# A change to a kernel

A Trainium2 kernel in raw Bass. Each change is traced through the code before it is run; then its result is given, and at the end why.

## The inputs

From the reference program:

~~~python
kernel_name = 'mk_lm_tower_d2_tok_ids1024_r4_96d724'
~~~

The reference program's inputs, by name, type and shape:

~~~text
x: int32 [2, 1024]
L0_tok_W: float32 [256, 50257]
L0_attn_Wq: float32 [256, 256]
L0_attn_Wk: float32 [256, 256]
L0_attn_Wv: float32 [256, 256]
L0_attn_Wo: float32 [256, 256]
L0_ffn_W_up: float32 [64, 1024]
L0_ffn_A_up: float32 [64, 64, 32]
L0_ffn_B_up: float32 [64, 64, 32]
L0_ffn_scale_up: float32 [1]
L0_ffn_bias_up: float32 [4096]
L0_ffn_W_down: float32 [64, 4096]
L0_ffn_A_down: float32 [64, 32, 64]
L0_ffn_B_down: float32 [64, 32, 64]
L0_ffn_scale_down: float32 [1]
L0_ffn_bias_down: float32 [1024]
L1_attn_Wq: float32 [256, 256]
L1_attn_Wk: float32 [256, 256]
L1_attn_Wv: float32 [256, 256]
L1_attn_Wo: float32 [256, 256]
L1_ffn_g_info: float32 [12, 2, 256]
L1_ffn_W_qkv: float32 [256, 768]
L1_ffn_W_proj: float32 [256, 256]
L1_ffn_b_proj: float32 [256]
~~~

## The kernel

This version passes the check below. Parts that the changes do not touch are left out, as marked.

~~~python
from contextlib import ExitStack
import concourse.bass as bass
from concourse import mybir
F32 = mybir.dt.float32
BF16 = mybir.dt.bfloat16
I32 = mybir.dt.int32
U32 = mybir.dt.uint32
ALU = mybir.AluOpType
ACT = mybir.ActivationFunctionType
AX = mybir.AxisListType
P = 128
BATCH, SEQ, D = 2, 1024, 256
HEADS, HD = 16, 16
TOK = BATCH * SEQ
NT = TOK // P
TPB = SEQ // P
QK = 2 * D
COMPS = 6
KS = COMPS * HD
REG = 5
NEG = -1e30
SCALE = HD ** -0.5
# ... lines 23 to 31 left out
C_ID, C_MASK, C_MASKT, C_COS, C_SIN, C_REG, C_TOKM = 0, 128, 256, 384, 512, 640, 656
C_ONES, C_W = 688, 816
def scope(nc, ctx):
    def sb(name, shape, dt):
        return ctx.enter_context(nc.sbuf_tensor(name, shape, dt))
    def ps(name, shape, dt=F32):
        return ctx.enter_context(nc.psum_tensor(name, shape, dt))
    def sem(name):
        return ctx.enter_context(nc.semaphore(name))
    return sb, ps, sem
def part(i, n):
    return slice(i * n, (i + 1) * n) if isinstance(i, int) else bass.ds(i * n, n)
def at(i, n):
    return slice(i, i + n) if isinstance(i, int) else bass.ds(i, n)
def recycle(nc):
    ids = sorted(nc.released_uncleared_semaphores)
    start = 0
    for i in range(1, len(ids) + 1):
        if i == len(ids) or ids[i] != ids[i - 1] + 1:
# ... lines 51 to 57 stand in the diff
        block = ctx.enter_context(nc.Block())
        @block.sync
        def _(sp):
            sp.dma_start(ids[:, :], ids_dram).then_inc(ids_in, 16)
            sp.dma_start(const[:, :], const_dram).then_inc(const_in, 16)
# ... lines 63 to 72 stand in the diff
            for t in range(NT):
                nc.gpsimd.indirect_dma_start(
                    out=h[:, t * D:(t + 1) * D], out_offset=None, in_=table,
                    in_offset=bass.IndirectOffsetOnAxis(ap=ids[:, t:t + 1], axis=0)).then_inc(rows_in, 16)
            pool.wait_ge(rows_in, 16 * NT)
def statistics(nc, h, mean, rstd, name):
    with ExitStack() as ctx:
        sb, ps, sem = scope(nc, ctx)
# ... lines 81 to 86 left out
        block = ctx.enter_context(nc.Block())
# ... lines 88 to 109 left out
        def _(act):
            act.wait_ge(var_done, 1)
            nc.scalar.activation(root[:, :], ve[:, :], ACT.Sqrt).then_inc(root_done, 1)
def project(nc, h, mean, rstd, const, identb, w_qk_dram, w_v_dram, QT, KT, V, rope, name, gauge=None):
    with ExitStack() as ctx:
        sb, ps, sem = scope(nc, ctx)
# ... lines 116 to 120 left out
        cross = sb(f"{name}_cross", [P, QK], F32)
        rest = sb(f"{name}_rest", [P, QK], F32)
# ... lines 123 to 128 stand in the diff
        st_ps = [ps(f"{name}_st_ps{j}", [P, 8 * P], BF16) for j in range(4)]
        w_in, xn_ready, xT_turned, xT_ready = sem("w_in"), sem("xn_ready"), sem("xT_turned"), sem("xT_ready")
        qkv_ready, v_used = sem("qkv_ready"), sem("v_used")
        turn_part, rot_ready, hi_ready, rest_ready, mid_ready = (
            sem("turn_part"), sem("rot_ready"), sem("hi_ready"), sem("rest_ready"), sem("mid_ready"))
# ... lines 134 to 140 stand in the diff
            gq, gdot, gnorm = gauge
            gtmp = sb(f"{name}_gtmp", [P, D], F32)
        block = ctx.enter_context(nc.Block())
        @block.sync
# ... lines 145 to 151 stand in the diff
                pe.wait_ge(xn_ready, t + 1)
                for c in range(2):
                    mm = pe.transpose(xT_ps[:, c * P:(c + 1) * P], xn[0][:, c * P:(c + 1) * P], ident)
                mm.then_inc(xT_turned, 1)
            def products(t):
# ... lines 157 to 164 left out
            def turn_stack(t):
# ... lines 166 to 169 left out
                for j in range(4):
                    for g in range(8):
                        mm = pe.transpose(st_ps[j][0:KS, g * P:(g + 1) * P],
                                          stack[:, j // 2, (j % 2) * 8 + g, :], identb[:, :])
                    mm.then_inc(stack_turned, 1)
# ... lines 175 to 184 stand in the diff
            def norm(t):
                dve.wait_ge(xT_turned, t)
                nc.vector.tensor_scalar(xn[0][:, :], h[:, part(t, D)], mean[:, part(t, 1)],
                                        rstd[:, part(t, 1)], ALU.subtract, ALU.mult).then_inc(xn_ready, 1)
            def rotate(t, t_in_batch):
# ... lines 190 to 196 stand in the diff
                    q4 = qk_ps[:, :].rearrange("p (g i c) -> p g i c", i=HD // 2, c=2)
                    c4 = cross[:, :].rearrange("p (g i c) -> p g i c", i=HD // 2, c=2)
                    for c in range(2):
                        sin = const[:, at(t_in_batch * HD + C_SIN, HD)].rearrange(
                            "p (i c) -> p i c", c=2)[:, :, c].unsqueeze(1).broadcast_to([P, 2 * HEADS, HD // 2])
                        nc.vector.tensor_tensor(c4[:, :, :, c], q4[:, :, :, 1 - c], sin, ALU.mult).then_inc(turn_part, 1)
# ... lines 203 to 209 stand in the diff
                    dve.wait_ge(gauged, 4 * t + 1)
                    nc.vector.tensor_reduce(gnorm[:, part(t, HEADS)],
                                            gtmp[:, :].rearrange("p (g d) -> p g d", d=HD), AX.X, ALU.add).then_inc(gauged, 1)
                    dve.wait_ge(gauged, 4 * t + 2)
# ... lines 214 to 218 left out
            def assemble(t):
# ... lines 220 to 231 left out
            def copy_out(t):
                for j in range(2):
# ... lines 234 to 251 stand in the diff
            def copy_x(t):
# ... lines 253 to 261 stand in the diff
                act.wait_ge(rest_ready, t + 1)
                act.wait_ge(low_ready, 2 * t)
                nc.scalar.copy(mid[:, :], rest[:, :]).then_inc(mid_ready, 1)
            def copy_out(t):
                for j in range(2):
# ... lines 267 to 285 stand in the diff
                s5 = stack[:, :, :, :].rearrange("p a g (c d) -> p a g c d", d=HD)
                r4 = rest[:, :].rearrange("p (a g d) -> p a g d", a=2, d=HD)
# ... lines 288 to 302 stand in the diff
        mxp = sb(f"{name}_mxp", [P, 2, TPB], F32)
        mx = sb(f"{name}_mx", [P, TPB], F32)
        negm = sb(f"{name}_negm", [P, TPB, KE], BF16)
        oT = sb(f"{name}_oT", [P, 2 * P], F32)
# ... lines 307 to 338 stand in the diff
            m3 = M[rows, (b * TPB + t0) * HEADS * P:(b * TPB + t0 + n) * HEADS * P].rearrange(
                "p (t x) -> p t x", t=n)
# ... lines 341 to 382 stand in the diff
                    diag = causal and q0 == kb
                    mm = pe.matmul(wide[w][:, col:col + tiles * P].rearrange("p (t x) -> p t x", t=tiles),
# ... lines 385 to 388 left out
                mm.then_inc(scores_ready[w], 1)
            def values(b, r, kb):
                w, n = kb % 2, num(b, r)
                if kb == 0:
# ... lines 393 to 472 stand in the diff
                nc.vector.tensor_scalar(negm[:, :, KM], mx[:, :], -1.0, None, ALU.mult).then_inc(hi_set, 1)
# ... lines 474 to 502 stand in the diff
            nc.vector.memset(vst[:, :, :], 0.0).then_inc(consts_set, 1)
            dve.wait_ge(consts_set, 4)
            nc.vector.memset(vst[:, :, HD:HD + 1], 1.0).then_inc(ones_set, 1)
            run = per_head(dve, head)
            for b in range(BATCH):
                if extra is not None:
# ... lines 509 to 568 stand in the diff
        w = sb(f"{name}_w", [P, 2, D], F32)
        stage = [sb(f"{name}_stage{i}", [P, D], F32) for i in range(2)]
# ... lines 571 to 584 left out
        ident = const[:, C_ID:C_ID + P]
        block = ctx.enter_context(nc.Block())
# ... lines 587 to 600 left out
        def _(pool):
            with pool.Fori(0, NT // 2) as s:
                for i in range(2):
                    pool.wait_ge(turned[i], s)
                    nc.gpsimd.tensor_copy(stage[i][:, :], ctx_in[:, at(s * 2 * D + i * D, D)]).then_inc(staged[i], 1)
# ... lines 606 to 625 left out
        def _(act):
            with act.Fori(0, NT // 2) as s:
                for i in range(2):
                    act.wait_ge(turned[i], s + 1)
                    act.wait_ge(y_ready[i], s)
                    nc.scalar.copy(cT[i][:, :], cT_ps[i][:, :]).then_inc(cT_ready[i], 1)
        @block.vector
        def _(dve):
            with dve.Fori(0, NT // 2) as s:
                for i in range(2):
                    dve.wait_ge(y_ready[i], s + 1)
                    hs = h[:, at(s * 2 * D + i * D, D)]
# ... lines 638 to 652 stand in the diff
    nc.vector.tensor_tensor(tmp, tmp, x, ALU.mult).then_inc(done, 1)
    dve.wait_ge(done, base + 2)
    nc.vector.tensor_tensor(tmp, tmp, root, ALU.add).then_inc(done, 1)
    dve.wait_ge(done, base + 3)
    nc.vector.tensor_scalar(root, tmp, 0.5, None, ALU.mult).then_inc(done, 1)
    dve.wait_ge(done, base + 4)
def gauge_vector(nc, gq, g_dram):
    with ExitStack() as ctx:
        sb, ps, sem = scope(nc, ctx)
# ... lines 662 to 665 left out
        g_in, step, n2_ready, root_ready = sem("g_in"), sem("step"), sem("n2_ready"), sem("root_ready")
        block = ctx.enter_context(nc.Block())
        @block.sync
        def _(sp):
            sp.dma_start(gq[:, :], g_dram[0, 0:1, :].broadcast_to([P, D])).then_inc(g_in, 16)
            sp.wait_ge(g_in, 16)
# ... lines 672 to 687 left out
        def _(act):
            act.wait_ge(n2_ready, 1)
            nc.scalar.activation(root[:, :], n2[:, :], ACT.Sqrt).then_inc(root_ready, 1)
def group_tokens(nc, const, identb, gdot, gnorm, QT, KT, QX, pen):
    with ExitStack() as ctx:
        sb, ps, sem = scope(nc, ctx)
        NTH = NT * HEADS
        KM, KE = KS + 2, KS + 4
# ... lines 696 to 705 left out
        rows = sb("gt_rows", [P, 2, NT, KE], BF16)
# ... lines 707 to 713 left out
        step, root_ready, ends_ready, ends_all, flags_ready = (
            sem("step"), sem("root_ready"), sem("ends_ready"), sem("ends_all"), sem("flags_ready"))
# ... lines 716 to 719 left out
        block = ctx.enter_context(nc.Block())
        @block.scalar
        def _(act):
            nc.scalar.activation(root[:, :], gnorm[:, :], ACT.Sqrt).then_inc(root_ready, 1)
            for i in range(4):
                act.wait_ge(rows_turned, i + 1)
                nc.scalar.copy(rowT[KS:KS + 2, i // 2, (i % 2) * TPB * P:(i % 2 + 1) * TPB * P],
                               row_ps[i][KS:KS + 2, :]).then_inc(rowT_ready, 1)
# ... lines 728 to 784 left out
        def _(pool):
            pool.wait_ge(ends_ready, 1)
            nc.gpsimd.partition_all_reduce(endall[:, :], end1[:, :], P, bass.bass_isa.ReduceOp.max).then_inc(ends_all, 1)
# ... lines 788 to 829 left out
        sb, ps, sem = scope(nc, ctx)
        step = sem("step")
        block = ctx.enter_context(nc.Block())
# ... lines 833 to 840 left out
def mixture(nc, h, mean, rstd, const, T, x_scr, y_scr):
    with ExitStack() as ctx:
        sb, ps, sem = scope(nc, ctx)
# ... lines 844 to 855 left out
        X = sb("X", [D1, P * D1], F32)
# ... lines 857 to 876 left out
        ident = const[:, C_ID:C_ID + P]
        ones = const[:, C_ONES:C_ONES + F1]
# ... lines 879 to 889 left out
        with ExitStack() as part1:
            def sb1(name, shape, dt):
                return part1.enter_context(nc.sbuf_tensor(name, shape, dt))
            def ps1(name, shape, dt=F32):
                return part1.enter_context(nc.psum_tensor(name, shape, dt))
            def sem1(name):
                return part1.enter_context(nc.semaphore(name))
# ... lines 897 to 961 left out
        step, diag_ready, spread, offset_ready, gap_ready, gap_exp = (
            sem("step"), sem("diag_ready"), sem("spread"), sem("offset_ready"), sem("gap_ready"), sem("gap_exp"))
# ... lines 964 to 972 left out
        block = ctx.enter_context(nc.Block())
# ... lines 974 to 1159 left out
        sb, ps, sem = scope(nc, ctx)
        y = sb("am_y", [P, NT * D], F32)
        y_in, added, stored = [sem(f"y_in{c}") for c in range(4)], sem("added"), sem("stored")
        block = ctx.enter_context(nc.Block())
# ... lines 1164 to 1176 left out
        def _(dve):
            for c in range(4):
                dve.wait_ge(y_in[c], 16)
                hs = h[:, part(c, 4 * D)]
                nc.vector.tensor_tensor(hs, hs, y[:, part(c, 4 * D)], ALU.add).then_inc(added, 1)
            dve.wait_ge(added, 4)
def tower(nc, T, out, upto=99):
    with ExitStack() as ctx:
        def sb(name, shape, dt):
            return ctx.enter_context(nc.sbuf_tensor(name, shape, dt))
        h = sb("h", [P, NT * D], F32)
        const = sb("const_sb", [P, C_W], F32)
        identb = sb("identb", [P, P], BF16)
        ids = sb("ids_sb", [P, NT], I32)
        mean = sb("mean", [P, NT], F32)
        rstd = sb("rstd", [P, NT], F32)
        rows_in = ctx.enter_context(nc.semaphore("rows_in"))
        x_scr = nc.dram_tensor("x_scr", (TOK, D), F32, kind="Internal").ap()
        y_scr = nc.dram_tensor("y_scr", (TOK, D), F32, kind="Internal").ap()
        def attention(n, grouped=False, out_dram=None):
            with ExitStack() as layer:
                def lsb(name, shape, dt):
                    return layer.enter_context(nc.sbuf_tensor(f"L{n}_{name}", shape, dt))
                QT = lsb("QT", [KS + 4, NT * HEADS * P], BF16)
# ... lines 1201 to 1209 stand in the diff
                    QX = lsb("QX", [KS + 4, BATCH * HEADS * REG], BF16)
# ... lines 1211 to 1220 left out
                    extra = (QX, CX, pen)
                else:
                    statistics(nc, h, mean, rstd, f"L{n}s")
                    project(nc, h, mean, rstd, const, identb, T[f"L{n}_Wqk"], T[f"L{n}_Wv"], QT, KT, V, True, f"L{n}p")
                C = lsb("C", [P, NT * D], F32)
                attend(nc, const, identb, QT, KT, V, C, not grouped, f"L{n}a", extra)
                if grouped:
                    merge_registers(nc, C, CX)
                project_out(nc, h, C, const, T[f"L{n}_Wo"], f"L{n}o", T["L2_bias"] if grouped else None, out_dram)
        attention(0, out_dram=out if upto == 1 else None)
        if upto == 1:
# ... lines 1232 to 1243 left out
INPUTS = {
# ... lines 1245 to 1262 left out
    for base, table in ((C_COS, cos), (C_SIN, sin)):
# ... lines 1264 to 1299 left out
    T = {n: nc.dram_tensor(n, shape, dt, kind="ExternalInput").ap() for n, (shape, dt) in INPUTS.items()}
# ... lines 1301 to 1304 left out
~~~

## The check

Each version is built for the chip and then run in the instruction-level simulator with its race detector on. The run must end, and the outputs must be finite and agree with the reference within bounds. A version can fail by a data race, a semaphore race, a deadlock, NaN or inf, wrong values, a read of memory that it has not written, or a refusal by the build. The simulator fills memory that was never written with NaN and refuses most reads of bytes that still belong to an earlier tile.

## Change 1, to the kernel above

~~~diff
--- before.py
+++ after.py
@@ -51,7 +51,7 @@
             nc.sync.sem_clear(range(ids[start], ids[i - 1] + 1))
             start = i
     nc.all_engine_barrier()
-def embed(nc, h, const, identb, KT, ids, rows_in, ids_dram, table, const_dram):
+def embed(nc, h, const, identb, ids, rows_in, ids_dram, table, const_dram):
     with ExitStack() as ctx:
         sb, ps, sem = scope(nc, ctx)
         ids_in, const_in, made = sem("ids_in"), sem("const_in"), sem("made")
@@ -63,10 +63,9 @@
             sp.wait_ge(const_in, 16)
         @block.vector
         def _(dve):
-            nc.vector.memset(KT[KS:KS + 4, :], 1.0).then_inc(made, 1)
             dve.wait_ge(const_in, 16)
             nc.vector.tensor_copy(identb[:, :], const[:, C_ID:C_ID + P]).then_inc(made, 1)
-            dve.wait_ge(made, 2)
+            dve.wait_ge(made, 1)
         @block.gpsimd
         def _(pool):
             pool.wait_ge(ids_in, 16)
@@ -123,6 +122,7 @@
         hi = sb(f"{name}_hi", [P, QK], BF16)
         mid = sb(f"{name}_mid", [P, QK], BF16)
         stack = sb(f"{name}_stack", [P, 2, HEADS, KS], BF16)
+        ones = sb(f"{name}_ones", [4, HEADS * P], BF16)
         xT_ps = ps(f"{name}_xT_ps", [P, D])
         qk_ps = ps(f"{name}_qk_ps", [P, QK])
         v_ps = ps(f"{name}_v_ps", [P, D])
@@ -134,7 +134,7 @@
         low_ready, stack_part, stack_turned, bank_used = (
             sem("low_ready"), sem("stack_part"), sem("stack_turned"), sem("bank_used"))
         bank_used_act = sem("bank_used_act")
-        gauged = sem("gauged")
+        gauged, ones_made, ones_spread = sem("gauged"), sem("ones_made"), sem("ones_spread")
         ident = const[:, C_ID:C_ID + P]
         t3 = turned[:, :].rearrange("p (g i c) -> p g i c", g=2 * HEADS, c=2)
         if gauge is not None:
@@ -145,7 +145,11 @@
         def _(sp):
             sp.dma_start(wqk[:, :, :], w_qk_dram.rearrange("(c p) n -> p c n", p=P)).then_inc(w_in, 16)
             sp.dma_start(wv[:, :, :], w_v_dram.rearrange("(c p) n -> p c n", p=P)).then_inc(w_in, 16)
+            sp.wait_ge(ones_made, 1)
+            sp.dma_start(KT[KS:KS + 4, :].rearrange("p (t x) -> p t x", t=NT),
+                         ones[:, :].unsqueeze(1).broadcast_to([4, NT, HEADS * P])).then_inc(ones_spread, 16)
             sp.wait_ge(w_in, 32)
+            sp.wait_ge(ones_spread, 16)
         @block.tensor
         def _(pe):
             def turn_x(t):
@@ -175,10 +179,16 @@
             pe.wait_ge(w_in, 32)
             turn_x(0)
             products(0)
-            with pe.Fori(1, NT) as t:
-                turn_x(t)
+            turn_x(1)
+            products(1)
+            turn_x(2)
+            turn_stack(0)
+            with pe.Fori(2, NT - 1) as t:
+                products(t)
+                turn_x(t + 1)
                 turn_stack(t - 1)
-                products(t)
+            products(NT - 1)
+            turn_stack(NT - 2)
             turn_stack(NT - 1)
         @block.vector
         def _(dve):
@@ -190,7 +200,7 @@
                 dve.wait_ge(qkv_ready, t + 1)
                 if rope:
                     cos = const[:, at(t_in_batch * HD + C_COS, HD)].unsqueeze(1).broadcast_to([P, 2 * HEADS, HD])
-                    dve.wait_ge(low_ready, 2 * t)
+                    dve.wait_ge(rest_ready, t)
                     nc.vector.tensor_tensor(turned[:, :].rearrange("p (g d) -> p g d", d=HD),
                                             qk_ps[:, :].rearrange("p (g d) -> p g d", d=HD),
                                             cos, ALU.mult).then_inc(turn_part, 1)
@@ -203,7 +213,7 @@
                     dve.wait_ge(turn_part, 3 * t + 3)
                     nc.vector.tensor_tensor(turned[:, :], turned[:, :], cross[:, :], ALU.add).then_inc(rot_ready, 1)
                 else:
-                    dve.wait_ge(low_ready, 2 * t)
+                    dve.wait_ge(rest_ready, t)
                     nc.vector.tensor_copy(turned[:, :], qk_ps[:, :]).then_inc(rot_ready, 1)
                     dve.wait_ge(rot_ready, t + 1)
                     nc.vector.tensor_tensor(gtmp[:, :], turned[:, 0:D], turned[:, 0:D], ALU.mult).then_inc(gauged, 1)
@@ -234,18 +244,24 @@
                     dve.wait_ge(stack_turned, 4 * t + j + 1)
                     nc.vector.tensor_copy(QT[0:KS, at(t * HEADS * P + j * 8 * P, 8 * P)],
                                           st_ps[j][0:KS, :]).then_inc(bank_used, 1)
+            def tile(b, tb, first=False, last=False):
+                t = tb + b * TPB
+                if not last:
+                    norm(t + 1)
+                rotate(t, tb)
+                if not first:
+                    copy_out(t - 1)
+                assemble(t)
+            nc.vector.memset(ones[:, :], 1.0).then_inc(ones_made, 1)
             norm(0)
-            for b in range(BATCH):
-                with dve.Fori(0, TPB - 1) as tb:
-                    norm(tb + (b * TPB + 1))
-                    rotate(tb + b * TPB, tb)
-                    assemble(tb + b * TPB)
-                    copy_out(tb + b * TPB)
-                if b == 0:
-                    norm(TPB)
-                rotate(b * TPB + TPB - 1, TPB - 1)
-                assemble(b * TPB + TPB - 1)
-                copy_out(b * TPB + TPB - 1)
+            tile(0, 0, first=True)
+            tile(0, 1)
+            with dve.Fori(2, TPB) as tb:
+                tile(0, tb)
+            with dve.Fori(0, TPB - 1) as tb:
+                tile(1, tb)
+            tile(1, TPB - 1, last=True)
+            copy_out(NT - 1)
             dve.wait_ge(bank_used, 2 * NT)
         @block.scalar
         def _(act):
@@ -253,9 +269,10 @@
                 act.wait_ge(xT_turned, t + 1)
                 act.wait_ge(qkv_ready, t)
                 nc.scalar.copy(xT[:, :], xT_ps[:, :]).then_inc(xT_ready, 1)
-            def split(t):
+            def copy_v(t):
                 act.wait_ge(qkv_ready, t + 1)
                 nc.scalar.copy(V[:, part(t, D)], v_ps[:, :]).then_inc(v_used, 1)
+            def split(t):
                 act.wait_ge(rot_ready, t + 1)
                 act.wait_ge(stack_part, 6 * t)
                 nc.scalar.copy(hi[:, :], turned[:, :]).then_inc(hi_ready, 1)
@@ -267,19 +284,26 @@
                     act.wait_ge(stack_turned, 4 * t + j + 3)
                     nc.scalar.copy(KT[0:KS, at(t * HEADS * P + j * 8 * P, 8 * P)],
                                    st_ps[2 + j][0:KS, :]).then_inc(bank_used_act, 1)
+            def tile(t, first=False, last=False):
+                copy_v(t)
+                if not last:
+                    copy_x(t + 1)
+                split(t)
+                if not first:
+                    copy_out(t - 1)
             copy_x(0)
-            split(0)
-            with act.Fori(1, NT) as t:
-                copy_x(t)
-                copy_out(t - 1)
-                split(t)
+            tile(0, first=True)
+            tile(1)
+            with act.Fori(2, NT - 1) as t:
+                tile(t)
+            tile(NT - 1, last=True)
             copy_out(NT - 1)
             act.wait_ge(bank_used_act, 2 * NT)
         @block.gpsimd
         def _(pool):
-            with pool.Fori(0, NT) as t:
+            def tile(t):
                 pool.wait_ge(hi_ready, t + 1)
-                pool.wait_ge(mid_ready, t)
+                pool.wait_ge(low_ready, 2 * t)
                 nc.gpsimd.tensor_tensor(rest[:, :], turned[:, :], hi[:, :], ALU.subtract).then_inc(rest_ready, 1)
                 pool.wait_ge(mid_ready, t + 1)
                 pool.wait_ge(stack_turned, 4 * t)
@@ -288,15 +312,23 @@
                 m4 = mid[:, :].rearrange("p (a g d) -> p a g d", a=2, d=HD)
                 for a, c in ((0, 4), (1, 1)):
                     nc.gpsimd.tensor_tensor(s5[:, a, :, c, :], r4[:, a], m4[:, a], ALU.subtract).then_inc(low_ready, 1)
+            tile(0)
+            with pool.Fori(1, NT) as t:
+                tile(t)
 def attend(nc, const, identb, QT, KT, V, ctx_out, causal, name, extra=None):
     with ExitStack() as ctx:
         sb, ps, sem = scope(nc, ctx)
         CHUNKS = [(qt, c) for qt in range(TPB) for c in range((qt if causal else TPB - 1) // 4 + 1)]
         NCH = len(CHUNKS)
+        HALF = NCH // 2
         KM = KS + (0 if causal else 2)
         KE = KM + 2
-        USES = NCH + 2
-        assert USES % 2 == 0
+        G = TPB // 2
+        AHEAD = 6
+        BEFORE = [(0, 1), (1, 1), (1, 1), (1, 0), (0, 2), (1, 1), (1, 1), (0, 0)] if causal else \
+            [(0, 1), (1, 1), (1, 1), (1, 1), (1, 1), (1, 1), (1, 1), (1, 2)]
+        TURN = 4 if causal else 6
+        assert sum(x + y for x, y in BEFORE) == NCH
         maskb = sb(f"{name}_maskb", [P, 2 * P], BF16)
         vst = sb(f"{name}_vst", [P, TPB, 32], F32)
         probs = [sb(f"{name}_probs{i}", [P, SEQ], F32) for i in range(2)]
@@ -307,32 +339,29 @@
         rec = sb(f"{name}_rec", [P, TPB], F32)
         small = [ps(f"{name}_small{i}", [P, 512]) for i in range(2)]
         wide = [ps(f"{name}_wide{i}", [P, SEQ]) for i in range(2)]
-        out_ps = [ps(f"{name}_out{i}", [P, 512]) for i in range(2)]
+        out_ps = ps(f"{name}_out", [P, 512])
+        turn_ps = ps(f"{name}_turn", [P, 512])
         consts_set = sem("consts_set")
         small_filled = [sem("small_filled0"), sem("small_filled1")]
         small_used = [sem("small_used0"), sem("small_used1")]
         scores_ready = [sem("scores_ready0"), sem("scores_ready1")]
         probs_ready = [sem("probs_ready0"), sem("probs_ready1")]
         probs_used = [sem("probs_used0"), sem("probs_used1")]
-        max_part, mx_ready, hi_set, negm_ready, rows_ready = (
-            sem("max_part"), sem("mx_ready"), sem("hi_set"), sem("negm_ready"), sem("rows_ready"))
-        v_staged, oT_ready, rec_ready, head_done = sem("v_staged"), sem("oT_ready"), sem("rec_ready"), sem("head_done")
-        ones_set, pen_set, oT_part = sem("ones_set"), sem("pen_set"), sem("oT_part")
+        mx_ready, hi_set, negm_ready, max_turned, rows_ready = (
+            sem("mx_ready"), sem("hi_set"), sem("negm_ready"), sem("max_turned"), sem("rows_ready"))
+        v_staged, oT_ready, out_turned, rec_ready, divided = (
+            sem("v_staged"), sem("oT_ready"), sem("out_turned"), sem("rec_ready"), sem("divided"))
+        ones_set, pen_set = sem("ones_set"), sem("pen_set")
         if extra is not None:
             QX, ctx_x, pen = extra
             probs_x = sb(f"{name}_probs_x", [P, TPB * REG], F32)
             oT_x = sb(f"{name}_oT_x", [32, REG], F32)
             rec_x = sb(f"{name}_rec_x", [REG, 1], F32)
-            xscores_ready, xprobs_ready, xout_ready = sem("xscores_ready"), sem("xprobs_ready"), sem("xout_ready")
-            XS, XO = P, P
+            xscores_ready, xprobs_ready, xout_ready, oT_part, xdone = (
+                sem("xscores_ready"), sem("xprobs_ready"), sem("xout_ready"), sem("oT_part"), sem("xdone"))
+            XO = 2 * P
         ident = const[:, C_ID:C_ID + P]
         block = ctx.enter_context(nc.Block())
-        def use(b, k, r):
-            return k % 2, r * (USES // 2) + (b * HEADS * (USES // 2) + k // 2)
-        def chunk_use(b, j, r, first):
-            return use(b, j, 0) if first else use(b, NCH + 1 + j, r)
-        def end_use(b, r, last):
-            return use(b, NCH + 1 + (0 if last else NCH + 1), r)
         def tile_of(M, rows, b, r, t):
             return M[rows, at(r * P + (b * TPB + t) * HEADS * P, P)]
         def tiles_of(M, rows, b, r, t0, n):
@@ -341,42 +370,46 @@
             return m3[:, :, at(r * P, P)]
         def num(b, r):
             return r + b * HEADS
+        def uses(n, kb):
+            return n * (TPB // 2) + kb // 2
         def per_head(eng, body):
             def run(b):
-                with eng.Fori(0, HEADS - 1) as r:
-                    body(b, r, False)
-                body(b, HEADS - 1, True)
+                body(b, 0, True, 2)
+                body(b, 1, False, 2)
+                with eng.Fori(1, HEADS // 2 - 1) as pair:
+                    for i in range(2):
+                        body(b, pair * 2 + i, False, 2)
+                body(b, HEADS - 2, False, 1)
+                body(b, HEADS - 1, False, 0)
             return run
         @block.tensor
         def _(pe):
-            def max_scores(b, r, j, first):
+            def max_scores(b, r, j):
                 qt, c = CHUNKS[j]
-                nxt = 0 if first else r + 1
-                bank, before = chunk_use(b, j, r, first)
+                bank = j % 2
                 tiles = min(4, qt + 1 - 4 * c) if causal else 4
                 diag = causal and qt // 4 == c
-                pe.wait_ge(small_used[bank], before)
+                pe.wait_ge(small_used[bank], num(b, r) * HALF + j // 2)
                 out = small[bank][:, 0:tiles * P].rearrange("p (t x) -> p t x", t=tiles)
-                mm = pe.matmul(out, tile_of(QT, slice(0, KM), b, nxt, qt),
-                               tiles_of(KT, slice(0, KM), b, nxt, 4 * c, tiles), start=True, stop=not diag)
+                mm = pe.matmul(out, tile_of(QT, slice(0, KM), b, r, qt),
+                               tiles_of(KT, slice(0, KM), b, r, 4 * c, tiles), start=True, stop=not diag)
                 if diag:
                     mm = pe.matmul(small[bank][:, (tiles - 1) * P:tiles * P], identb[:, :], maskb[:, 0:P],
                                    start=False, stop=True)
                 mm.then_inc(small_filled[bank], 1)
-            def turn_max(b, r, first):
-                bank, before = chunk_use(b, NCH, r, first)
-                pe.wait_ge(negm_ready, num(b, 0 if first else r + 1) + 1)
-                pe.wait_ge(small_used[bank], before)
-                rows = small[bank][:, :].bitcast(BF16)
+            def turn_max(b, r, sums_before):
+                pe.wait_ge(negm_ready, num(b, r) + 1)
+                pe.wait_ge(divided, sums_before)
+                rows = turn_ps[:, :].bitcast(BF16)
                 for t in range(TPB):
                     mm = pe.transpose(rows[0:KE, t * P:(t + 1) * P], negm[:, t, :], identb[:, :])
-                mm.then_inc(small_filled[bank], 1)
+                mm.then_inc(max_turned, 1)
             def exp_scores(b, r, kb):
                 w, n = kb % 2, num(b, r)
                 first_q = kb if causal else 0
                 if kb == 0:
                     pe.wait_ge(rows_ready, n + 1)
-                pe.wait_ge(probs_ready[w], n * (TPB // 2) + kb // 2)
+                pe.wait_ge(probs_ready[w], uses(n, kb))
                 for q0 in range(first_q, TPB, 4):
                     tiles = min(4, TPB - q0)
                     col = (q0 - first_q) * P
@@ -393,80 +426,85 @@
                     pe.wait_ge(v_staged, n + 1)
                     pe.wait_ge(oT_ready, n)
                     if extra is not None:
-                        pe.wait_ge(xprobs_ready, n + 1)
-                pe.wait_ge(probs_ready[w], n * (TPB // 2) + kb // 2 + 1)
+                        extra_values(b, r)
+                pe.wait_ge(probs_ready[w], uses(n, kb) + 1)
                 first_q = kb if causal else 0
-                for qt in range(first_q, TPB):
-                    g = qt % 4
-                    mm = pe.matmul(out_ps[qt // 4][32 * g:32 * g + 32, 0:P], vst[:, kb, :],
-                                   probs[w][:, (qt - first_q) * P:(qt - first_q + 1) * P],
-                                   start=kb == 0, stop=kb == (qt if causal else TPB - 1))
+                for g in range(first_q // 2, G):
+                    q0, q1 = max(2 * g, first_q), 2 * g + 2
+                    mm = pe.matmul(out_ps[32 * g:32 * g + 32, (q0 % 2) * P:2 * P], vst[:, kb, :],
+                                   probs[w][:, (q0 - first_q) * P:(q1 - first_q) * P], start=kb == 0,
+                                   stop=kb >= 2 * g if causal else kb == TPB - 1, skip_group_check=causal)
                 mm.then_inc(probs_used[w], 1)
             def extra_scores(b, r):
-                n = num(b, r)
-                pe.wait_ge(rows_ready, n + 1)
-                pe.wait_ge(xprobs_ready, n)
-                pe.wait_ge(oT_ready, n)
                 for kb in range(TPB):
-                    mm = pe.matmul(out_ps[1][:, XS + kb * REG:XS + (kb + 1) * REG],
-                                   tile_of(KT, slice(0, KE), b, r, kb), QX[0:KE, part(n, REG)],
-                                   start=True, stop=True)
+                    mm = pe.matmul(turn_ps[:, kb * REG:(kb + 1) * REG], tile_of(KT, slice(0, KE), b, r, kb),
+                                   QX[0:KE, part(num(b, r), REG)], start=True, stop=True)
                 mm.then_inc(xscores_ready, 1)
             def extra_values(b, r):
                 pe.wait_ge(xprobs_ready, num(b, r) + 1)
                 for kb in range(TPB):
-                    mm = pe.matmul(out_ps[0][0:32, XO:XO + REG], vst[:, kb, :],
+                    mm = pe.matmul(out_ps[0:32, XO:XO + REG], vst[:, kb, :],
                                    probs_x[:, kb * REG:(kb + 1) * REG], start=kb == 0, stop=kb == TPB - 1)
                 mm.then_inc(xout_ready, 1)
-            def turn_out(b, r, last):
-                bank, before = end_use(b, r, last)
-                pe.wait_ge(oT_ready, num(b, r) + 1)
-                pe.wait_ge(small_used[bank], before)
+            def turn_out(n):
+                pe.wait_ge(oT_ready, n + 1)
                 for c in range(2):
-                    mm = pe.transpose(small[bank][:, c * P:(c + 1) * P], oT[:, c * P:(c + 1) * P], ident)
+                    mm = pe.transpose(turn_ps[:, c * P:(c + 1) * P], oT[:, c * P:(c + 1) * P], ident)
                 if extra is not None:
-                    mm = pe.transpose(small[bank][0:REG, 2 * P:2 * P + 32], oT_x[:, :],
-                                      const[0:32, C_ID:C_ID + 32])
-                mm.then_inc(small_filled[bank], 1)
-            def head(b, r, last):
-                done = 0
-                if extra is not None:
-                    extra_scores(b, r)
+                    mm = pe.transpose(turn_ps[0:REG, XO:XO + 32], oT_x[:, :], const[0:32, C_ID:C_ID + 32])
+                mm.then_inc(out_turned, 1)
+            def head(b, r, first, more):
+                n = num(b, r)
+                chunks = [(1, j) for j in range(AHEAD, NCH)] + [(2, j) for j in range(AHEAD)]
+                def ahead(count):
+                    for _ in range(count):
+                        step, j = chunks.pop(0)
+                        if step <= more:
+                            max_scores(b, r + step, j)
                 for kb in range(TPB):
-                    upto = NCH * (kb + 1) // TPB if not causal else min(NCH, 2 * (kb + 1), kb + 5)
-                    while not last and done < upto:
-                        max_scores(b, r, done, False)
-                        done += 1
+                    ahead(BEFORE[kb][0])
                     exp_scores(b, r, kb)
-                    if kb >= 1:
-                        values(b, r, kb - 1)
-                assert last or done == NCH
-                values(b, r, TPB - 1)
-                if extra is not None:
-                    extra_values(b, r)
-                if not last:
-                    turn_max(b, r, False)
-                turn_out(b, r, last)
+                    if kb == 0 and extra is not None:
+                        extra_scores(b, r)
+                    if kb == 0:
+                        ahead(BEFORE[0][1])
+                        continue
+                    if kb == 1 and not first:
+                        values(b, r - 1, TPB - 1)
+                    ahead(BEFORE[kb][1])
+                    if kb == TURN and more:
+                        turn_max(b, r + 1, n)
+                    if kb == 1 and not first:
+                        if extra is not None:
+                            pe.wait_ge(xprobs_ready, n + 1)
+                        turn_out(num(b, r - 1))
+                    values(b, r, kb - 1)
+                if not more:
+                    values(b, r, TPB - 1)
+                    pe.wait_ge(divided, n)
+                    turn_out(n)
             pe.wait_ge(consts_set, 4)
             run = per_head(pe, head)
             for b in range(BATCH):
                 for j in range(NCH):
-                    max_scores(b, 0, j, True)
-                turn_max(b, 0, True)
+                    max_scores(b, 0, j)
+                turn_max(b, 0, b * HEADS)
+                for j in range(AHEAD):
+                    max_scores(b, 1, j)
                 run(b)
         @block.vector
         def _(dve):
-            def maxima(b, r, first):
-                n = num(b, 0 if first else r + 1)
-                for j, (qt, c) in enumerate(CHUNKS):
-                    bank, before = chunk_use(b, j, r, first)
+            def maxima(b, r, js):
+                for j in js:
+                    qt, c = CHUNKS[j]
                     tiles = min(4, qt + 1 - 4 * c) if causal else 4
-                    dve.wait_ge(small_filled[bank], before + 1)
-                    nc.vector.tensor_reduce(mxp[:, c, qt:qt + 1], small[bank][:, 0:tiles * P], AX.X,
-                                            ALU.max).then_inc(small_used[bank], 1)
-                for j in (NCH - 2, NCH - 1):
-                    bank, before = chunk_use(b, j, r, first)
-                    dve.wait_ge(small_used[bank], before + 1)
+                    dve.wait_ge(small_filled[j % 2], num(b, r) * HALF + (j // 2 + 1))
+                    nc.vector.tensor_reduce(mxp[:, c, qt:qt + 1], small[j % 2][:, 0:tiles * P], AX.X,
+                                            ALU.max).then_inc(small_used[j % 2], 1)
+            def negated(b, r):
+                n = num(b, r)
+                for bank in range(2):
+                    dve.wait_ge(small_used[bank], (n + 1) * HALF)
                 nc.vector.tensor_tensor(mx[:, :], mxp[:, 0, :], mxp[:, 1, :], ALU.max).then_inc(mx_ready, 1)
                 dve.wait_ge(mx_ready, n + 1)
                 dve.wait_ge(rows_ready, n)
@@ -474,29 +512,34 @@
                 dve.wait_ge(hi_set, n + 1)
                 nc.vector.scalar_tensor_tensor(negm[:, :, KM + 1], mx[:, :], -1.0, negm[:, :, KM],
                                                ALU.mult, ALU.subtract).then_inc(negm_ready, 1)
-            def divide(b, r, last):
+            def divide(b, r):
                 n = num(b, r)
-                bank, before = end_use(b, r, last)
-                rows = small[bank][:, 0:2 * P].rearrange("p (t x) -> p t x", x=32)
-                if last:
-                    bank_before, before_that = end_use(b, r - 1, False)
-                    dve.wait_ge(small_used[bank_before], before_that + 1)
-                dve.wait_ge(small_filled[bank], before + 1)
-                nc.vector.reciprocal(rec[:, :].unsqueeze(2), rows[:, :, HD:HD + 1]).then_inc(rec_ready, 1)
+                rows = turn_ps[:, 0:2 * P].rearrange("p (c g x) -> p c g x", c=2, x=32)
+                rec3 = rec[:, :].rearrange("p (c g) -> p c g", c=2)
+                dve.wait_ge(out_turned, n + 1)
+                nc.vector.reciprocal(rec3.unsqueeze(3), rows[:, :, :, HD:HD + 1]).then_inc(rec_ready, 1)
                 if extra is not None:
-                    nc.vector.reciprocal(rec_x[:, :], small[bank][0:REG, 2 * P + HD:2 * P + HD + 1]).then_inc(rec_ready, 1)
+                    nc.vector.reciprocal(rec_x[:, :], turn_ps[0:REG, XO + HD:XO + HD + 1]).then_inc(rec_ready, 1)
                 dve.wait_ge(rec_ready, (n + 1) * (1 if extra is None else 2))
                 if extra is not None:
-                    nc.vector.tensor_scalar(ctx_x[:, part(n, HD)], small[bank][0:REG, 2 * P:2 * P + HD],
-                                            rec_x[:, 0:1], None, ALU.mult).then_inc(head_done, 1)
-                dst = ctx_out[:, b * TPB * D:(b + 1) * TPB * D].rearrange("p (t x) -> p t x", t=TPB)
-                nc.vector.tensor_tensor(dst[:, :, at(r * HD, HD)], rows[:, :, 0:HD],
-                                        rec[:, :].unsqueeze(2).broadcast_to([P, TPB, HD]),
-                                        ALU.mult).then_inc(small_used[bank], 1)
-            def head(b, r, last):
-                if not last:
-                    maxima(b, r, False)
-                divide(b, r, last)
+                    nc.vector.tensor_scalar(ctx_x[:, part(n, HD)], turn_ps[0:REG, XO:XO + HD],
+                                            rec_x[:, 0:1], None, ALU.mult).then_inc(xdone, 1)
+                dst = ctx_out[:, b * TPB * D:(b + 1) * TPB * D].rearrange("p (g c x) -> p c g x", g=G, c=2)
+                nc.vector.tensor_tensor(dst[:, :, :, at(r * HD, HD)], rows[:, :, :, 0:HD],
+                                        rec3.unsqueeze(3).broadcast_to([P, 2, G, HD]), ALU.mult).then_inc(divided, 1)
+            def head(b, r, first, more):
+                if more:
+                    maxima(b, r + 1, range(AHEAD, AHEAD + 3))
+                if not first:
+                    divide(b, r - 1)
+                if more:
+                    maxima(b, r + 1, range(AHEAD + 3, NCH))
+                    negated(b, r + 1)
+                if more > 1:
+                    maxima(b, r + 2, range(AHEAD))
+                if not more:
+                    dve.wait_ge(divided, num(b, r))
+                    divide(b, r)
             nc.vector.tensor_copy(maskb[:, :], const[:, C_MASK:C_MASK + 2 * P]).then_inc(consts_set, 1)
             nc.vector.memset(mxp[:, :, :], -3e38).then_inc(consts_set, 1)
             nc.vector.memset(negm[:, :, :], 0.0).then_inc(consts_set, 1)
@@ -509,60 +552,59 @@
                     dve.wait_ge(rows_ready, b * HEADS)
                     nc.vector.tensor_copy(negm[:, :, KS:KS + 2], pen[:, b * TPB * 2:(b + 1) * TPB * 2].rearrange(
                         "p (t c) -> p t c", c=2)).then_inc(pen_set, 1)
-                maxima(b, 0, True)
+                maxima(b, 0, range(NCH))
+                negated(b, 0)
+                maxima(b, 1, range(AHEAD))
                 run(b)
-            for bank in range(2):
-                dve.wait_ge(small_used[bank], BATCH * HEADS * (USES // 2))
+            dve.wait_ge(divided, BATCH * HEADS)
         @block.scalar
         def _(act):
-            def rows(b, r, first):
-                bank, before = chunk_use(b, NCH, r, first)
-                act.wait_ge(small_filled[bank], before + 1)
-                nxt = 0 if first else r + 1
-                src = small[bank][:, :].bitcast(BF16)[KS:KE, :].rearrange("p (t x) -> p t x", t=TPB)
-                nc.scalar.copy(tiles_of(QT, slice(KS, KE), b, nxt, 0, TPB), src).then_inc(rows_ready, 1)
-                act.wait_ge(rows_ready, num(b, nxt) + 1)
-                act.sem_inc(small_used[bank], 1)
-            def head(b, r, last):
+            def rows(b, r):
+                act.wait_ge(max_turned, num(b, r) + 1)
+                src = turn_ps[:, :].bitcast(BF16)[KS:KE, :].rearrange("p (t x) -> p t x", t=TPB)
+                nc.scalar.copy(tiles_of(QT, slice(KS, KE), b, r, 0, TPB), src).then_inc(rows_ready, 1)
+            def copy_sums(n):
+                act.wait_ge(probs_used[1], (n + 1) * (TPB // 2))
+                if extra is not None:
+                    nc.scalar.copy(oT_x[:, :], out_ps[0:32, XO:XO + REG]).then_inc(oT_part, 1)
+                    act.wait_ge(oT_part, n + 1)
+                nc.scalar.copy(oT[:, :], out_ps[:, 0:2 * P]).then_inc(oT_ready, 1)
+            def head(b, r, first, more):
                 n = num(b, r)
-                if extra is not None:
-                    act.wait_ge(xscores_ready, n + 1)
-                    act.wait_ge(xout_ready, n)
-                    nc.scalar.activation(probs_x[:, :], out_ps[1][:, XS:XS + TPB * REG], ACT.Exp,
-                                         scale=SCALE).then_inc(xprobs_ready, 1)
                 for kb in range(TPB):
                     w = kb % 2
                     cols = (TPB - kb if causal else TPB) * P
-                    act.wait_ge(scores_ready[w], n * (TPB // 2) + kb // 2 + 1)
-                    act.wait_ge(probs_used[w], n * (TPB // 2) + kb // 2)
+                    act.wait_ge(scores_ready[w], uses(n, kb) + 1)
+                    act.wait_ge(probs_used[w], uses(n, kb))
                     nc.scalar.activation(probs[w][:, 0:cols], wide[w][:, 0:cols], ACT.Exp,
                                          scale=SCALE).then_inc(probs_ready[w], 1)
-                act.wait_ge(probs_used[1], (n + 1) * (TPB // 2))
-                act.wait_ge(rec_ready, n * (1 if extra is None else 2))
-                if extra is not None:
-                    act.wait_ge(xout_ready, n + 1)
-                nc.scalar.copy(oT[:, 0:P], out_ps[0][:, 0:P]).then_inc(oT_part, 1)
-                if extra is not None:
-                    nc.scalar.copy(oT_x[:, :], out_ps[0][0:32, XO:XO + REG]).then_inc(oT_part, 1)
-                act.wait_ge(oT_part, (n + 1) * (1 if extra is None else 2))
-                nc.scalar.copy(oT[:, P:2 * P], out_ps[1][:, 0:P]).then_inc(oT_ready, 1)
-                if not last:
-                    rows(b, r, False)
+                    if kb == 0:
+                        if extra is not None:
+                            act.wait_ge(xscores_ready, n + 1)
+                            act.wait_ge(xout_ready, n)
+                            nc.scalar.activation(probs_x[:, :], turn_ps[:, 0:TPB * REG], ACT.Exp,
+                                                 scale=SCALE).then_inc(xprobs_ready, 1)
+                        if not first:
+                            copy_sums(num(b, r - 1))
+                    if kb == TURN and more:
+                        rows(b, r + 1)
+                if not more:
+                    copy_sums(n)
             run = per_head(act, head)
             for b in range(BATCH):
-                rows(b, 0, True)
+                rows(b, 0)
                 run(b)
         @block.gpsimd
         def _(pool):
+            def stage(b, r):
+                pool.wait_ge(probs_used[1], num(b, r) * (TPB // 2))
+                src = V[:, b * TPB * D:(b + 1) * TPB * D].rearrange("p (t x) -> p t x", t=TPB)
+                nc.gpsimd.tensor_copy(vst[:, :, 0:HD], src[:, :, at(r * HD, HD)]).then_inc(v_staged, 1)
             pool.wait_ge(ones_set, 1)
             for b in range(BATCH):
-                with pool.Fori(0, HEADS) as r:
-                    n = num(b, r)
-                    pool.wait_ge(probs_used[1], n * (TPB // 2))
-                    if extra is not None:
-                        pool.wait_ge(xout_ready, n)
-                    src = V[:, b * TPB * D:(b + 1) * TPB * D].rearrange("p (t x) -> p t x", t=TPB)
-                    nc.gpsimd.tensor_copy(vst[:, :, 0:HD], src[:, :, at(r * HD, HD)]).then_inc(v_staged, 1)
+                stage(b, 0)
+                with pool.Fori(1, HEADS) as r:
+                    stage(b, r)
 def project_out(nc, h, ctx_in, const, w_dram, name, bias_dram=None, out_dram=None):
     with ExitStack() as ctx:
         sb, ps, sem = scope(nc, ctx)
@@ -638,15 +680,6 @@
                     nc.vector.tensor_tensor(hs, y_ps[i][:, :], hs, ALU.add).then_inc(added[i], 1)
             for i in range(2):
                 dve.wait_ge(added[i], NT // 2)
-def set_ones(nc, KT):
-    with ExitStack() as ctx:
-        sb, ps, sem = scope(nc, ctx)
-        made = sem("made")
-        block = ctx.enter_context(nc.Block())
-        @block.vector
-        def _(dve):
-            nc.vector.memset(KT[KS:KS + 4, :], 1.0).then_inc(made, 1)
-            dve.wait_ge(made, 1)
 def refined_root(dve, nc, root, x, tmp, done, base):
     nc.vector.reciprocal(tmp, root).then_inc(done, 1)
     dve.wait_ge(done, base + 1)
@@ -1201,9 +1234,7 @@
                 KT = lsb("KT", [KS + 4, NT * HEADS * P], BF16)
                 V = lsb("V", [P, NT * D], F32)
                 if n == 0:
-                    embed(nc, h, const, identb, KT, ids, rows_in, T["ids"], T["tok_W"], T["const"])
-                else:
-                    set_ones(nc, KT)
+                    embed(nc, h, const, identb, ids, rows_in, T["ids"], T["tok_W"], T["const"])
                 gauge = extra = None
                 if grouped:
                     CX = lsb("CX", [REG, BATCH * D], F32)
~~~

### Trace

1. The hunks in order.
   - `embed` loses its KT memset, and its final wait becomes `made` 1.
   - `project` gains `ones` [4, 2048] bf16, semaphores `ones_made` and `ones_spread`, and a DMA into KT rows 96..99.
   - The PE, DVE and ACT orders in `project` are skewed. `rotate` waits on `rest_ready` and Pool waits on `low_ready`.
   - `attend` gets one `out_ps` bank and one `turn_ps` bank, new counts on `small`, chunks started up to two heads ahead, and sums turned one head late.
   - Pool's staging drops its `xout_ready` wait. `set_ones` goes away, and `tower` follows.

2. Who writes the ones? DVE fills `ones` and increments `ones_made`. SP waits 1, then copies through a step-0 source into `(t x)` with x = 2048, 16 times over 4 partitions. The source repeats and the destination names each element once. SP waits `ones_spread` 16 before the block ends. ACT's KT writes take rows 0:96, so they are disjoint. `statistics` takes no KT, and `attend` comes later. `group_tokens` takes `gdot` and `gnorm` that `project` fills, so it must come later too, though its call line is left out. Growth is 4096 bytes, present only inside `project`; the total cannot be formed from the printed lines.

3. Project, first trips.
   - PE: `turn_x(0)`, `products(0)`, `turn_x(1)`, `products(1)`, `turn_x(2)`, `turn_stack(0)`.
   - DVE tile 0: norm(1), rotate(0), assemble(0). Tile 1: norm(2), rotate(1), copy_out(0), assemble(1).
   - ACT tile 0: V(0), copy_x(1), split(0). Tile 1: V(1), copy_x(2), split(1), copy_out(0).

   Can this lock? `turn_x(2)` needs `xn_ready` 3, which norm(2) gives after assemble(0). Assemble(0) depends on split(0) and Pool tile 0, neither of which depends on `turn_x(2)`. ACT's copy_x(2) needs `xT_turned` 3, and PE reaches it. Copy_out(0) needs `stack_turned` 1..4 from `turn_stack(0)`, issued right after. No cycle.

4. Middle and last trips. At t=7 PE does products(7), turn_x(8), turn_stack(6). Norm(8) heads DVE tile 7, and copy_x(8) follows V(7). At the end, turn_x(15) is issued at t=14, then products(15), turn_stack(14), turn_stack(15). DVE's last tile has copy_out(14), assemble(15), copy_out(15), so `bank_used` reaches 32. Counts match.

5. Is `turned` overwritten too early? `rest_ready` t means Pool's subtraction for t-1 is complete, and that had waited `hi_ready` t, so ACT's read is complete too. Pool's low parts read `rest` and `mid`, not `turned`. For `rest`, `low_ready` 2t follows Pool's `mid_ready` t wait, so it covers ACT's `mid` read and Pool's own reads. `xT_ps`: `turn_x(t+1)` follows `products(t)`, which consumes the `xT` that ACT copied. The waits inside `products`, notably the one guarding `qk_ps` now that `turn_stack(t-1)` no longer precedes it, are left out, so nothing there supports a fault.

6. Attend, chunk counts. Causal NCH is 12, HALF 6, and BEFORE sums 1+2+2+1+2+2+2+0 = 12. Otherwise NCH is 16, with 1+2·6+3 = 16. Head 0's prologue consumes all chunks of head 0 and chunks 0..5 of head 1. Then each head takes 6.. of r+1 and 0..5 of r+2. `per_head` gives 0, 1, pairs 2..13, then 14 with more=1 and 15 with more=0. Every head receives HALF fills per bank, so `num * HALF + j // 2` agrees with DVE's `+ 1`, also at b=1 starting from 96 or 128.

7. Can DVE's divide block `small`? By kb 1 PE has issued chunks 6, 7, 8, then `turn_out(n-1)`. DVE takes exactly three chunks, then divides. Before `turn_max` PE has issued 8 causal chunks at kb 4, so two belong to r+2 and need only r+1's chunks consumed. Non-causal at kb 6 it has issued 13, so chunk 2 of r+2 needs DVE's chunk 0 of r+2. That follows `negated(r+1)`, whose `rows_ready` wait was met before this head's first `exp_scores`. No cycle.

8. `turn_ps` has four uses: `turn_max`, extra scores, `turn_out`, and their readers. `exp_scores` kb 0 waits `rows_ready` n+1, so ACT's read of the max rows precedes extra scores and `turn_out`. `turn_out(n-1)` follows `xprobs_ready` n+1. `turn_max` for r+1 waits `divided` n, exactly heads 0..n-1. In a first head, `extra_values` has already waited for `xprobs_ready`. Head 15 waits `divided` n before its second turn. Batch 1 starts with `divided` 16. The Trainium skill's PSUM page makes two engines in one bank and quadrant an error, and each handover here has a wait.

9. `out_ps` and `oT`. `values(n,7)` brings `probs_used[1]` to 4(n+1), and ACT then copies. `values(n+1,0)` waits `oT_ready` n+1 before overwriting. ACT's next write of `oT` waits for values that stand after `turn_out` on PE, whose matmuls complete in program order by the skill's TensorE page. `vst` is restaged after `values(n-1,7)`. `extra_values` now precedes those values, so dropping `xout_ready` on Pool is covered.

10. Accumulation. Group g holds q=2g and 2g+1 in quadrant g. At kb=0 each matmul starts over 256 columns. At kb=1 g=0 writes columns 128:256 without start, adding where bits are set. At kb=7 only g=3's second half is written. The extra group closes before g=0's start, which by the skill's PSUM page clears bits and not data, so its XO columns survive for ACT. After turning, column c·128+32g+x is token tile 2g+c, and `(g c x) -> p c g x` agrees with it. `skip_group_check` covers adding after the stop. PSUM is 2+4+1+1 = 8 banks.

11. DVE reuse of `rec`: for ordinary heads the PE chain `divided` → `turn_max` → `turn_out` orders it, and the last head has an explicit wait. `negated` waits both banks at (n+1)·HALF before reading `mxp`, and `mx_ready` before the next maxima overwrite it.

12. Nothing printed yields a fault. The riskiest new access is shared `turn_ps`, closed by `pe.wait_ge(divided, sums_before)` together with the `rows_ready` and `xprobs_ready` waits. The remaining doubt is the left-out `qk_ps` wait in `products`. The forecast is a pass.

Verdict before the run: it passes the check (chance of passing: 82 in 100).

### Result

The version passed the check.

## Why change 1 passed

A near version failed with a semaphore race:

~~~text
SemaphoreRace: SP (I-114) waits for semaphore $102 const_in >= 16, which can be met by DVE (I-58) (incremented it to 1), SP (I-53) (incremented it to 17) and also by SP (I-53) (incremented it to 17): on hardware the wait may pass after either.
~~~

From that version to this one (the hunks that bear on the fault; 16 others are left out):

~~~diff
--- before.py
+++ after.py
@@ -52,5 +52,5 @@
             start = i
     nc.all_engine_barrier()
-def embed(nc, h, const, identb, KT, QT, ids, rows_in, ids_dram, table, const_dram):
+def embed(nc, h, const, identb, ids, rows_in, ids_dram, table, const_dram):
     with ExitStack() as ctx:
         sb, ps, sem = scope(nc, ctx)
@@ -64,9 +64,7 @@
         @block.vector
         def _(dve):
-            nc.vector.memset(KT[KS:KS + 4, :], 1.0).then_inc(made, 1)
-            nc.vector.memset(QT[KS:KS + 4, :], 0.0).then_inc(const_in, 1)
-            dve.wait_ge(const_in, 17)
+            dve.wait_ge(const_in, 16)
             nc.vector.tensor_copy(identb[:, :], const[:, C_ID:C_ID + P]).then_inc(made, 1)
-            dve.wait_ge(made, 2)
+            dve.wait_ge(made, 1)
         @block.gpsimd
         def _(pool):
@@ -147,5 +146,9 @@
             sp.dma_start(wqk[:, :, :], w_qk_dram.rearrange("(c p) n -> p c n", p=P)).then_inc(w_in, 16)
             sp.dma_start(wv[:, :, :], w_v_dram.rearrange("(c p) n -> p c n", p=P)).then_inc(w_in, 16)
+            sp.wait_ge(ones_made, 1)
+            sp.dma_start(KT[KS:KS + 4, :].rearrange("p (t x) -> p t x", t=NT),
+                         ones[:, :].unsqueeze(1).broadcast_to([4, NT, HEADS * P])).then_inc(ones_spread, 16)
             sp.wait_ge(w_in, 32)
+            sp.wait_ge(ones_spread, 16)
         @block.tensor
         def _(pe):
@@ -1219,7 +1235,5 @@
                 V = lsb("V", [P, NT * D], F32)
                 if n == 0:
-                    embed(nc, h, const, identb, KT, QT, ids, rows_in, T["ids"], T["tok_W"], T["const"])
-                else:
-                    set_ones(nc, KT)
+                    embed(nc, h, const, identb, ids, rows_in, T["ids"], T["tok_W"], T["const"])
                 gauge = extra = None
                 if grouped:
~~~

The near version broke in `embed`. Its DVE line `nc.vector.memset(QT[KS:KS + 4, :], 0.0).then_inc(const_in, 1)` added 1 to the semaphore that the constants DMA raises by 16, while SP still ran `sp.wait_ge(const_in, 16)`. The message names exactly this: DVE (I-58) takes it to 1, SP (I-53) to 17, and the wait for 16 lies between. The Trainium skill's DMA page says each engine's share raises the semaphore separately and only the full count means all data landed. With the extra 1, 15 of the 16 suffice. The near version's DVE wait for 17 needed both sources; SP's wait for 16 did not.

In this version that memset is gone, `const_in` has one incrementer, and SP and DVE both wait for its full 16. `made` has one increment and `dve.wait_ge(made, 1)`. The ones DMA uses its own `ones_spread`, waited at 16, and `ones_made` orders its source.

The other large risk is the shared `turn_ps`. `pe.wait_ge(divided, sums_before)`, `rows_ready` and, in the grouped layer, `xprobs_ready` order its handovers. No near run tests these.

On a chip. No chip run of this version is shown, and a pass in the simulator leaves that open.

The trace in hindsight. The forecast was right. Steps 7 and 8 decided most of it: the chunk order cannot lock and `turn_ps` is handed over by waits. The recounts hold: `BEFORE` sums to 12 and 16, 8 chunks precede the causal `turn_max` and 13 the other, batch 1 starts at 96 or 128, and PSUM takes 8 banks. The gap is in step 2: it follows `ones_made` and `ones_spread` but never counts the incrementers of `const_in`, where the near version failed. Step 5 left open the unprinted waits in `products`, and step 2 the space total and the unprinted `group_tokens` call; the pass settles these for the simulator and build only.

To carry over. When initialisation is moved or removed around a DMA, list every incrementer of the DMA's semaphore and check each wait on it: a wait for 16 is sound only if nothing but that DMA can contribute to the 16.
